# A change to a kernel

A Trainium2 kernel in raw Bass. Each change is traced through the code before it is run; then its result is given, and at the end why.

## The inputs

From the reference program:

~~~python
kernel_name = 'mk_macaron_d4_jaxref_r8_46a4c3'
~~~

The reference program's inputs, by name, type and shape:

~~~text
L0_attn_x: float32 [2, 1024, 128]
L0_attn_log_A: float32 [128]
L0_attn_B_w: float32 [128, 128]
L0_attn_B_b: float32 [128]
L0_attn_C_w: float32 [128, 128]
L0_attn_C_b: float32 [128]
L0_ffn_cn_w1: float32 [128, 128]
L0_ffn_cn_b1: float32 [128]
L0_ffn_cn_w2: float32 [128, 64]
L0_ffn_cn_b2: float32 [64]
L0_ffn_cn_w3: float32 [64, 32]
L0_ffn_cn_b3: float32 [32]
L0_ffn_cn_w4: float32 [32, 1]
L0_ffn_cn_b4: float32 [1]
L0_ffn_gc_w1: float32 [128, 64]
L0_ffn_gc_b1: float32 [64]
L0_ffn_gc_w2: float32 [64, 32]
L0_ffn_gc_b2: float32 [32]
L0_ffn_gc_w3: float32 [32, 1]
L0_ffn_gc_b3: float32 [1]
L0_ffn_adaptive_range: float32 [1]
L1_attn_Wq: float32 [128, 128]
L1_attn_bq: float32 [128]
L1_attn_Wk: float32 [128, 128]
L1_attn_bk: float32 [128]
L1_attn_Wv: float32 [128, 128]
L1_attn_bv: float32 [128]
L1_attn_Wo: float32 [128, 128]
L1_attn_bo: float32 [128]
L1_ffn_router_w: float32 [128, 8]
L1_ffn_up_w: float32 [7, 128, 512]
L1_ffn_gate_w: float32 [7, 128, 512]
L1_ffn_down_w: float32 [7, 512, 128]
L1_ffn_shared_up_w: float32 [128, 512]
L1_ffn_shared_gate_w: float32 [128, 512]
L1_ffn_shared_down_w: float32 [512, 128]
L2_attn_norm_w: float32 [128]
L2_attn_norm_b: float32 [128]
L2_attn_qkv_w: float32 [384, 128]
L2_attn_qkv_b: float32 [384]
L2_attn_proj_w: float32 [128, 128]
L2_attn_proj_b: float32 [128]
L2_ffn_w1_w: float32 [512, 128]
L2_ffn_w1_s: float32 [512]
L2_ffn_w2_w: float32 [512, 128]
L2_ffn_w2_s: float32 [512]
L2_ffn_h1_w: float32 [512, 512]
L2_ffn_h1_s: float32 [512]
L2_ffn_h2_w: float32 [512, 512]
L2_ffn_h2_s: float32 [512]
L2_ffn_w3_w: float32 [128, 512]
L2_ffn_w3_s: float32 [128]
L3_attn_norm1_w: float32 [128]
L3_attn_norm2_w: float32 [128]
L3_attn_g_wq: float32 [128, 128]
L3_attn_g_kv_down: float32 [128, 32]
L3_attn_g_k_up: float32 [32, 32]
L3_attn_g_v_up: float32 [32, 32]
L3_attn_g_wo: float32 [128, 128]
L3_attn_l_wq: float32 [128, 128]
L3_attn_l_wk: float32 [128, 32]
L3_attn_l_wv: float32 [128, 32]
L3_attn_l_wo: float32 [128, 128]
L3_ffn_Wg: float32 [128, 32]
L3_ffn_W1: float32 [32, 128, 64]
L3_ffn_W2: float32 [32, 64, 128]
L3_ffn_W3: float32 [32, 128, 64]
L3_ffn_Ws1: float32 [128, 128]
L3_ffn_Ws2: float32 [128, 128]
L3_ffn_Ws3: float32 [128, 128]
~~~

## The kernel

This version passes the check below. Parts that the changes do not touch are left out, as marked.

~~~python
from contextlib import ExitStack
import numpy as np
import concourse.bass as bass
from concourse import mybir
ALU = mybir.AluOpType
ACT = mybir.ActivationFunctionType
AX = mybir.AxisListType
F32 = mybir.dt.float32
BF16 = mybir.dt.bfloat16
U16 = mybir.dt.uint16
I32 = mybir.dt.int32
P = 128
# ... lines 13 to 16 left out
CH = 512
NC = N // CH
TPC = CH // P
# ... lines 20 to 55 left out
class Core:
    def __init__(self, nc, ctx):
        self.nc, self.ctx = nc, ctx
# ... lines 59 to 66 left out
        self.zero = self.sb(ctx, "zero", [P, 8 * ROW])
# ... lines 68 to 71 left out
        self.psum = ctx.enter_context(nc.psum_tensor("psum", [P, 8, CH], F32))
    def sb(self, ctx, name, shape, dt=F32):
# ... lines 74 to 90 left out
    def constant_products(self, pe, bank, n, at=0, wide=2 * P):
        for _ in range(n):
            pe.matmul(self.psum[:, bank, at:at + wide], self.c("ident"), self.const[:, 0:wide], start=True, stop=True, skip_group_check=True)
# ... lines 94 to 96 left out
class LayerNorm:
    BANKS = (6, 7)
    def __init__(self, core, ctx, tag, banks=BANKS, ahead=0, call=None):
        self.k = core
        self.call = call
        self.banks = banks
# ... lines 103 to 109 left out
        self.xnT_ready = core.sem(ctx, tag + "xnT_ready")
        if call is not None:
            self.joined = core.sem(ctx, tag + "joined")
    def join(self, v, c):
        if self.call is None:
# ... lines 115 to 119 left out
    def statistics(self, v, c):
        k = self.k
        tiles = range(TPC * c, TPC * (c + 1))
        if self.call is not None:
# ... lines 124 to 136 left out
    def vector(self, v):
        self.statistics(v, self.ahead)
        for c in range(self.ahead, NC):
            if c + 1 < NC:
                self.statistics(v, c + 1)
            self.normalise(v, c)
# ... lines 143 to 150 left out
    def tensor(self, pe, c):
        k = self.k
        if c >= 2:
            pe.wait_ge(self.xnT_ready, c - 1)
        for t in range(TPC):
            if c >= self.ahead:
                pe.wait_ge(self.xn_ready, TPC * (c - self.ahead) + t + 1)
            ins = pe.transpose(k.psum[:, self.banks[c % len(self.banks)], t * P:(t + 1) * P], k.xn[:, TPC * c + t, :], k.c("ident"))
        ins.then_inc(self.turned, 1)
    def scalar(self, act, c):
        k = self.k
        act.wait_ge(self.turned, c + 1)
        act.activation(k.xnT[:, c * CH:(c + 1) * CH], k.psum[:, self.banks[c % len(self.banks)], :], ACT.Copy).then_inc(self.xnT_ready, 1)
class Ahead:
    def __init__(self, core, ctx, tag, src, dst, behind=None, rms_eps=None, grow=None, eps=LN_EPS):
# ... lines 166 to 213 left out
class FrontNorm:
    def __init__(self, core, ctx, tag, on_scalar=False, places=PLACES, banks=None, by_vector=()):
        self.k = core
        self.places = places
        self.banks = banks
        self.by_vector = by_vector
        self.minus = core.sb(ctx, tag + "minus", [P, NT]) if on_scalar else None
# ... lines 221 to 224 left out
        self.rstd_ready = core.sem(ctx, tag + "rstd_ready") if on_scalar else self.root_ready
        if on_scalar:
            self.minus_step = core.sem(ctx, tag + "minus_step")
        self.xn_ready = core.sem(ctx, tag + "xn_ready")
        if by_vector:
            self.xn_by_vector = core.sem(ctx, tag + "xn_by_vector")
        self.turned = core.sem(ctx, tag + "turned")
        self.xnT_ready = core.sem(ctx, tag + "xnT_ready")
    def tiles(self, p):
        return range(TPC * self.places[p], TPC * (self.places[p] + 1))
    def source(self, p, i):
        k = self.k
        if self.banks is None:
            return k.x[:, TPC * self.places[p] + i, :]
        return k.psum[:, self.banks[p], i * P:(i + 1) * P]
    def wait_rows(self, eng, p, n=TPC):
        if p in self.by_vector:
            eng.wait_ge(self.xn_by_vector, TPC * self.by_vector.index(p) + n)
# ... lines 243 to 251 left out
    def pool(self, g, p):
# ... lines 253 to 257 left out
        minus = self.minus is not None and p not in self.by_vector
# ... lines 259 to 266 left out
    def vector(self, v, p, from_x=False):
        k = self.k
        v.wait_ge(self.var_ready, TPC * (p + 1))
        v.wait_ge(self.root_ready, p + 1)
        done = self.xn_by_vector if p in self.by_vector else self.xn_ready
        for i, t in enumerate(self.tiles(p)):
            src = k.x[:, t, :] if from_x else self.source(p, i)
            v.tensor_scalar(k.xn[:, t, :], src, k.meanvar[:, t, 0:1], k.rstd[:, t:t + 1],
                            ALU.subtract, ALU.mult).then_inc(done, 1)
    def scalar(self, act, p):
        k = self.k
        act.wait_ge(self.rstd_ready, p + 1)
        for i, t in enumerate(self.tiles(p)):
            act.activation(k.xn[:, t, :], self.source(p, i), ACT.Identity, bias=self.minus[:, t:t + 1],
                           scale=k.rstd[:, t:t + 1]).then_inc(self.xn_ready, 1)
# ... lines 282 to 287 left out
    def copy(self, act, p, bank, total=None):
        k = self.k
        act.wait_ge(self.turned, p + 1)
        act.activation(k.xnT[:, p * CH:(p + 1) * CH], k.psum[:, bank, :], ACT.Copy, accum_out=total).then_inc(self.xnT_ready, 1)
# ... lines 292 to 304 left out
        a, _ = L0_COLS[name]
# ... lines 306 to 308 left out
def later_loads(core, sp, dram, loads, sorted_x, routed_y, cleared, shared_load):
# ... lines 310 to 314 left out
    for call in range(2):
        for rows in (sorted_x[call], routed_y[call][0:sorted_x[call].shape[0], :]):
            K, W = rows.shape[0] // (8 * P), 8 * rows.shape[1]
            zeros = core.zero[:, 0:W].unsqueeze(1).broadcast_to([P, K, W])
            sp.dma_start(rows.rearrange("(k p r) w -> p k (r w)", p=P, r=8), zeros).then_inc(cleared, 16)
def front_stage(core, w0, w0_in, w0_rest, first, later, tag):
# ... lines 321 to 323 left out
    L2_BANK, L3_BANK, CTX_BANK = 4, 6, 7
    TAIL_BANK = (4, 5, 7, 6)
# ... lines 326 to 328 left out
    HALF = P // 2
    def w(name, rows=P):
        a, n = L0_COLS[name]
        return w0[0:rows, a:a + n]
    with ExitStack() as ctx:
# ... lines 334 to 340 stand in the diff
        hid2 = core.sb(ctx, tag + "hid2", [P, NC // 2, CH])
        hid3 = core.sb(ctx, tag + "hid3", [64, NC // 2, CH])
        gate = core.sb(ctx, tag + "gate", [P, NC, CH])
        prod = core.sb(ctx, tag + "prod", [P, NC, CH])
        halves = core.sb(ctx, tag + "halves", [P, NC, CH])
# ... lines 346 to 388 left out
        def latest(eng, cyc, p):
            call, i = divmod(cyc, CYCLES)
            if i == 0:
                eng.wait_ge(norms[2 * call].xnT_ready, p + 1)
# ... lines 393 to 419 left out
        def _(v):
# ... lines 421 to 426 left out
                s.chain(v.tensor_reduce(behind[:, :], core.c("earlier"), AX.X, ALU.add))
# ... lines 428 to 438 left out
            def decay_row():
                v.wait_ge(decay_ready, 1)
                s.chain(v.tensor_scalar(decay[:, :], decay[:, :], 0.5, 0.5, ALU.mult, ALU.add))
                v.tensor_scalar(decays[:, :], core.zero[:, 0:CH], decay[:, 0:1], None, ALU.add).then_inc(decays_ready, 1)
# ... lines 443 to 508 left out
            v.memset(core.zero[:, :], 0.0).then_inc(core.zero_set, 1)
# ... lines 510 to 528 left out
            joined_statistics(2)
            joined_statistics(3)
            scan(0)
            scan(1)
            scanned_statistics(0)
# ... lines 534 to 539 stand in the diff
            norms[2].vector(v, 3)
            shifts(1)
            first_cycle(3)
            middle_cycle(4)
            last_cycle(5)
# ... lines 545 to 552 left out
        def _(pe):
# ... lines 554 to 559 left out
            def layer2(cyc, q):
                for p in (2 * q, 2 * q + 1):
                    pe.wait_ge(hid1_ready, cyc * NC + p + 1)
                    if cyc == CYCLES:
                        pe.wait_ge(kept, TAIL_BANK.index(L2_BANK + q) + 1)
# ... lines 565 to 567 left out
            def layer3(cyc, q):
                a, _ = L0_COLS["cn_w3"]
                pe.wait_ge(hid2_ready, cyc * PAIRS + q + 1)
                if cyc == CYCLES:
                    pe.wait_ge(kept, TAIL_BANK.index(L3_BANK + q) + 1)
                if L3_BANK + q == CTX_BANK:
# ... lines 574 to 582 left out
            def global_layer(call, i):
                name, rows, cols, src = (("gc_w1", 128, 64, ctx_sum), ("gc_w2", 64, 32, g1), ("gc_w3", 32, 128, g2))[i]
                dst = core.psum[0:cols, CTX_BANK, NB * i:NB * (i + 1)]
# ... lines 586 to 589 left out
                pe.wait_ge(norms[2 * call].xnT_ready, NC)
                if call:
                    pe.wait_ge(kept, TAIL_BANK.index(CTX_BANK) + 1)
# ... lines 593 to 619 left out
            def open_with_x(call, p):
                cyc = CYCLES * (call + 1) - 1
                bank = TAIL_BANK[p]
# ... lines 623 to 627 left out
                    pe.wait_ge(kept, p + 1)
                pe.matmul(core.psum[:, bank, :], core.c("ident"), x_of(p), start=True, stop=False, skip_group_check=True)
            def add_output(cyc, p):
                pe.wait_ge(out_ready, outs(cyc, p))
                for t in range(TPC):
# ... lines 633 to 638 stand in the diff
            def output_bias(p):
                row = w("C_b", 1).unsqueeze(1).broadcast_to([1, TPC, D])
                norms[1].wait_rows(pe, p)
                pe.matmul(core.psum[:, TAIL_BANK[p], :].rearrange("p (t d) -> p t d", d=D), core.c("ones")[0:1, :], row,
                          start=False, stop=False, skip_group_check=True)
            def output_product(p):
                pe.wait_ge(h_ready, p + 1)
                for t in range(TPC):
                    ins = pe.matmul(core.psum[:, TAIL_BANK[p], t * P:(t + 1) * P], h[:, p, t * P:(t + 1) * P], w("C_wT"),
# ... lines 648 to 660 stand in the diff
            head(0)
            cycle(1)
            layer4(1, 1)
            cycle(2)
            pe.wait_ge(w0_rest, 16)
# ... lines 666 to 669 left out
            add_output(2, 0)
            open_with_x(0, 1)
            add_output(2, 1)
            open_with_x(0, 2)
            add_output(2, 2)
# ... lines 675 to 694 stand in the diff
            layer1(3, 0)
            layer1(3, 1)
            norms[2].turn(pe, 2, 2)
            norms[2].turn(pe, 3, 3)
# ... lines 699 to 711 left out
            core.constant_products(pe, SCAN_BANK[0], 4)
        @block.scalar
        def _(act):
            def global_net(call, layer):
                act.wait_ge(ctx_pe, 3 * call + layer + 1)
                if layer == 0:
                    ins = act.activation(g1[:, :], core.psum[0:64, CTX_BANK, 0:NB], ACT.Gelu, bias=w("gc_b1", 64), scale=SUMS)
                elif layer == 1:
                    ins = act.activation(g2[:, :], core.psum[0:32, CTX_BANK, NB:2 * NB], ACT.Gelu, bias=w("gc_b2", 32))
                else:
                    act.wait_ge(half_ready, 2)
                    ins = act.activation(gth[:, :], core.psum[:, CTX_BANK, 2 * NB:3 * NB], ACT.Tanh, bias=half_b[:, 1:2], scale=0.5)
# ... lines 724 to 737 left out
            def sums_of(p):
                return ctx_sum[:, p:p + 1]
            def keep(call, p):
                if call == 0:
                    norms[2].wait_rows(act, p)
                else:
                    act.wait_ge(back, NC + LAST.index(p) + 1)
                    if p in NEXT:
                        act.wait_ge(norms[3].var_ready, TPC * (NEXT.index(p) + 1))
                act.activation(x_of(p), core.psum[:, TAIL_BANK[p], :], ACT.Copy).then_inc(kept, 1)
# ... lines 748 to 778 left out
            norms[0].copy(act, 0, 0, sums_of(0))
            norms[0].copy(act, 1, 1, sums_of(1))
            act.wait_ge(w0_in, 16)
            gelu1(0, 0)
            norms[0].copy(act, 2, 2, sums_of(2))
            gelu1(0, 1)
            norms[0].copy(act, 3, 3, sums_of(3))
# ... lines 786 to 791 left out
            norms[1].copy(act, 0, SCAN_BANK[0])
            norms[1].scalar(act, 1)
            input_bias(0)
            norms[1].copy(act, 1, SCAN_BANK[1])
            norms[1].scalar(act, 2)
            input_bias(1)
            norms[1].copy(act, 2, SCAN_BANK[2])
            norms[1].scalar(act, 3)
            input_bias(2)
            norms[1].copy(act, 3, SCAN_BANK[3])
# ... lines 802 to 816 stand in the diff
            cycle(5)
            for p in range(NC):
                keep(1, p)
def top1_stage(core, ahead, w1, w1_in, dram_experts, shared, shared_in, sorted_x, routed_y, cleared, scattered, returned, call, tag, later=False, last_work=None):
    nc = core.nc
    E, HT = 8, 4
# ... lines 823 to 833 left out
    with ExitStack() as ctx:
        ln = LayerNorm(core, ctx, tag, ahead=ahead)
# ... lines 836 to 923 left out
        def _(act):
# ... lines 925 to 953 left out
            if last_work is not None:
                last_work(act)
        @block.tensor
        def _(pe):
            pe.wait_ge(w1_in, 16)
            def logits(c):
                pe.wait_ge(ln.xnT_ready, c + 1)
# ... lines 961 to 969 left out
            def shared_gate(n):
                c, j = divmod(n if n < SHARED else n - BLOCKS, HT)
                xc = core.xnT[:, c * CH:(c + 1) * CH]
                if n == 0:
                    pe.wait_ge(shared_in, 16)
                if n >= 2:
                    pe.wait_ge(silu_ready, n - 1)
                pe.matmul(core.psum[:, GATE[n % 2], :], shared[:, GATE_AT + j * P:GATE_AT + (j + 1) * P], xc, start=True, stop=True).then_inc(gate_pe, 1)
            def shared_upper(n):
                c, j = divmod(n if n < SHARED else n - BLOCKS, HT)
                xc = core.xnT[:, c * CH:(c + 1) * CH]
                if 2 <= n < EARLY + 2:
                    pe.wait_ge(upper_ready, n - 1)
                elif n >= EARLY + 2:
                    hid_done(pe, n - 2)
                pe.matmul(core.psum[:, UP[n % 2], :], shared[:, UP_AT + j * P:UP_AT + (j + 1) * P], xc, start=True, stop=True).then_inc(up_pe, 1)
            def shared_up(n):
                shared_gate(n)
                shared_upper(n)
# ... lines 989 to 1018 left out
            def down(k, e):
                pe.wait_ge(hidT_ready, k + 1)
                pe.wait_ge(out_read, FRONT + k - 1)
                for j in range(HT):
                    ins = pe.matmul(core.psum[:, DOWN[(FRONT + k) % 2], 0:D], block_hidT[:, k % 2, j * P:(j + 1) * P], weights(e, DOWN_AT + j * P, D),
                                    start=(j == 0), stop=(j == HT - 1))
# ... lines 1025 to 1040 stand in the diff
                shared_up(n)
            shared_down(1)
            shared_down(2)
            pe.wait_ge(table_ready, 1)
            pe.wait_ge(experts_in, 16 * (E - 1))
# ... lines 1046 to 1065 left out
            core.constant_products(pe, HIDT, 9 if later else 3)
# ... lines 1067 to 1176 left out
def mlp_stage(core, w2, w2_in, tag, ahead, norms, call=None):
    nc = core.nc
    HT = 4
# ... lines 1180 to 1193 left out
    with ExitStack() as ctx:
        ln = LayerNorm(core, ctx, tag, ahead=ahead, call=call)
# ... lines 1196 to 1256 left out
        def _(act):
# ... lines 1258 to 1268 left out
            def keep(u, p, which, read_by):
                for j in range(HALF):
                    act.wait_ge(product_pe, multiplied(u, p, j))
                    if u and read_by is not None:
                        act.wait_ge(summed, sum_of(u - 1, read_by, j))
                    dst = kept[:, which, j, :] if which < 2 else result(u, HALF + j, 1)
                    act.activation(dst, core.psum[:, BANK_A + j, :], ACT.Copy).then_inc(kept_ready, 1)
            def gelu(u, row, side, which=None):
                scale = ("sh1", "sh2")[u // 2]
                for j in range(HALF):
                    dst = result(u, HALF * row + j, side)
                    if which is None:
# ... lines 1281 to 1286 left out
            for u in range(UNITS):
                keep(u, P1, 0, C11)
                gelu(u, 0, 0, C11)
                keep(u, P6, 1, C21)
                keep(u, P5, 2, None)
# ... lines 1292 to 1295 left out
        def _(pe):
            pe.wait_ge(w2_in, 16)
            ln.tensor(pe, 0)
            for c in range(NC):
                pe.wait_ge(ln.xnT_ready, c + 1)
# ... lines 1301 to 1372 left out
            core.constant_products(pe, BANK_A, 11 if call is not None else 6)
        @block.vector
        def _(v):
# ... lines 1376 to 1379 left out
            if call is not None:
# ... lines 1381 to 1393 left out
            for c in range(NC):
                for j in range(HT):
                    n = c * HT + j
                    if call is not None and n == 1:
                        ln.statistics(v, 2)
                    if call is not None and n == 2:
# ... lines 1400 to 1468 left out
class Norm:
    BANKS = (6, 7)
    def __init__(self, core, ctx, tag, src, dst, rms=False, eps=LN_EPS, ahead=0, grow=None):
# ... lines 1472 to 1480 left out
        self.xnT_ready = core.sem(ctx, tag + "xnT_ready")
# ... lines 1482 to 1500 left out
    def vector(self, v):
        self.statistics(v, self.ahead)
        for c in range(self.ahead, NC):
            if c + 1 < NC:
                self.statistics(v, c + 1)
            self.normalise(v, c)
# ... lines 1507 to 1522 left out
    def tensor(self, pe, c):
        k = self.k
        if c >= 2:
            pe.wait_ge(self.xnT_ready, c - 1)
# ... lines 1527 to 1531 left out
    def scalar(self, act, c, gain=1.0, bias=0.0):
        k = self.k
        act.wait_ge(self.turned, c + 1)
        act.activation(k.xnT[:, c * CH:(c + 1) * CH], k.psum[:, self.BANKS[c % 2], :], ACT.Identity, bias=bias, scale=gain).then_inc(self.xnT_ready, 1)
class Stacks:
    PARTS = 3
    GUARDS = slice(96, 96 + PARTS)
    def __init__(self, core, ctx, tag, sems, scratch, rows, key_shape, ring, ahead, pair=1):
# ... lines 1540 to 1548 left out
    def blank(self, sp, zero, blanked):
        unused = slice(self.PARTS ** 2 * HD, P)
        k = self.ks[unused, :, :, :].rearrange("r s h t -> r (s h t)") if len(self.ks.shape) == 4 else self.ks[unused, :, :].rearrange("r s t -> r (s t)")
        for rows in (self.qs[unused, :, :, :, :].rearrange("r s f h t -> r (s f h t)"), k):
            dst = rows.bitcast(F32).rearrange("r (n c) -> r n c", c=CH)
            sp.dma_start(dst, zero[unused, 0:CH].unsqueeze(1).broadcast_to(dst.shape)).then_inc(blanked, 16)
# ... lines 1555 to 1567 left out
        step, odd = divmod(c, self.pair)
# ... lines 1569 to 1597 left out
    def scalar(self, act, p):
        for i, step in enumerate(self.steps):
            source = self.stacks.last[i]
            if p:
                act.wait_ge(self.rest_ready[i], p)
                source = self.rest[i]
            elif step >= 2:
                act.wait_ge(self.spilled[i][step % 2], 16 * (self.stacks.PARTS, self.stacks.pair)[i] * (step // 2))
            act.activation(self.parts[i][:, p, step % 2, :], source, ACT.Copy).then_inc(self.part_ready[i], 1)
    def vector(self, v, p):
        for i, step in enumerate(self.steps):
            v.wait_ge(self.part_ready[i], p)
            if p > 1:
                v.wait_ge(self.rest_ready[i], p - 1)
            v.tensor_tensor(self.rest[i], self.stacks.last[i] if p == 1 else self.rest[i], self.parts[i][:, p - 1, step % 2, :],
                            ALU.subtract).then_inc(self.rest_ready[i], 1)
# ... lines 1614 to 1618 left out
class Split:
# ... lines 1620 to 1652 left out
    def sync_all(self, sp):
        half = NC // NB
        self.stacks.blank(sp, self.k.zero, self.blanked)
# ... lines 1656 to 1662 left out
class BankSplit:
    PARTS = 3
    def __init__(self, core, ctx, tag, banks, stacks):
        self.k, self.banks, self.stacks = core, banks, stacks
# ... lines 1667 to 1675 left out
    def part(self, act, step, p, i):
# ... lines 1677 to 1682 left out
        act.activation(self.parts[i][:, p, step % 2, :], self.banks[i][step % 2], ACT.Copy).then_inc(self.part_ready[i], 1)
    def subtract(self, pe, step, p, i):
        n = self.banks[i][step % 2].shape[0]
        pe.wait_ge(self.part_ready[i], self.PARTS * step + p)
        pe.matmul(self.banks[i][step % 2], self.minus[0:n, 0:n], self.parts[i][:, p - 1, step % 2, :], start=False, stop=True,
# ... lines 1688 to 1690 left out
    def sync_all(self, sp):
        half = NC // NB
        self.stacks.blank(sp, self.k.zero, self.blanked)
# ... lines 1694 to 1714 left out
    def scalar(self, act):
        act.wait_ge(self.w3_in, 16)
        for f, name in enumerate(("cos", "sin")):
            for g in range(GROUP):
                dst = self.wide[:, f, :, g * GROUP * HD:(g + 1) * GROUP * HD].rearrange("p k (d h) -> p k d h", h=GROUP)
                src = self.w(name).rearrange("p (k d) -> p k d", d=HD).unsqueeze(3).broadcast_to([P, self.TILES, HD, GROUP])
                act.activation(dst, src, ACT.Copy).then_inc(self.wide_ready, 1)
def rope_project_stage(core, w3, w3_in, rope, v_all, stacks, tag):
# ... lines 1723 to 1730 left out
    with ExitStack() as ctx:
        ln = LayerNorm(core, ctx, tag, banks=(NORM_BANK, V_BANK, NORM_BANK, NORM_BANK))
# ... lines 1733 to 1757 left out
        def _(pe):
            def product(c, n):
                i, turned = ORDER[n]
                pe.wait_ge(ln.xnT_ready, c + 1)
# ... lines 1762 to 1766 left out
            def values(c):
                pe.wait_ge(ln.xnT_ready, 2 if c == 0 else c + 1)
# ... lines 1769 to 1773 left out
            for i in range(2):
                pe.matmul(totals[i], core.zero[0:1, 0:P], core.zero[0:1, 0:CH], start=True, stop=True).then_inc(seeded, 1)
# ... lines 1776 to 1790 left out
            pe.wait_ge(ln.xnT_ready, NC - 1)
# ... lines 1792 to 1803 left out
            core.constant_products(pe, NORM_BANK, 8)
# ... lines 1805 to 1884 left out
def attend_guarded_stage(core, late_load, masks, masks_in, v_all, stacks, ones, w_out, w_out_in, b_out, out, tag, norms):
# ... lines 1886 to 1893 left out
    LAG = 2
    SLOTS = 3
    MAX_BANK = (3, 4, 5)
    O_BANK = (6, 7)
# ... lines 1898 to 1947 left out
    with ExitStack() as ctx:
# ... lines 1949 to 2064 left out
        def _(pe):
            pe.wait_ge(masks_in, 16)
            pe.wait_ge(w_out_in, 16)
            pe.matmul(core.psum[:, O_BANK[1], 0:D], b_out[0], b_out[1], start=True, stop=True).then_inc(bias_pe, 1)
            def bank_of(i):
                if i >= len(MAX_BANK):
                    pe.wait_ge(max_read, i - len(MAX_BANK) + 1)
# ... lines 2072 to 2077 stand in the diff
                last = hi == (qt + 1) * P
                for k, hh in enumerate(range(h0, h0 + heads)):
                    end = k == heads - 1
                    ins = by_quarters(pe, bank[:, k * wide:(k + 1) * wide], qs[0:ROWS, n % RING, qt // KPH, hh, qt % KPH * P:(qt % KPH + 1) * P], ks[0:ROWS, n % RING, hh, lo:hi],
                                      start=k == 0, stop=end and not last)
# ... lines 2083 to 2097 left out
            def scores(n, u):
# ... lines 2099 to 2105 left out
                if count >= SLOTS:
                    pe.wait_ge(probs_ready, count - SLOTS + 1)
                bank = core.psum[:, count % SLOTS, :]
# ... lines 2109 to 2170 left out
            core.constant_products(pe, MAX_BANK[0], 3)
            for b in range(BLOCKS - LAG, BLOCKS):
                values(GROUPS - 1, b)
            core.constant_products(pe, MAX_BANK[0], 1)
            turn(GROUPS - 1, 1)
            core.constant_products(pe, MAX_BANK[0], 1)
            pe.wait_ge(o_ready, 2 * GROUPS)
            project_turn(NC - 1, O_BANK[1])
            core.constant_products(pe, MAX_BANK[0], 1)
            project(NC - 1, O_BANK[0])
        @block.scalar
        def _(act):
            def exps(n, u):
# ... lines 2184 to 2189 left out
                src = core.psum[:, count % SLOTS, 0:heads * wide].rearrange("p (h q) -> p h q", q=wide)
# ... lines 2191 to 2284 left out
def attend_causal_stage(core, masks, masks_in, v_all, stacks, w_out, w_out_in, out, tag, norms):
# ... lines 2286 to 2292 left out
    LAG = 2
    SLOTS = 3
    O_BANK = (6, 7)
# ... lines 2296 to 2312 left out
    with ExitStack() as ctx:
# ... lines 2314 to 2319 left out
        keep = core.sb(ctx, tag + "keep", [P, P])
# ... lines 2321 to 2371 left out
        def _(pe):
            pe.wait_ge(w_out_in, 16)
            def scores(n, u):
# ... lines 2375 to 2379 left out
                if count >= SLOTS:
                    pe.wait_ge(probs_ready, count - SLOTS + 1)
                for hh in range(h0, h0 + heads):
                    bank, off = place(hh, heads, wide, count % SLOTS)
                    end = hh == h0 + heads - 1 or place(hh + 1, heads, wide, count % SLOTS)[0] != bank
# ... lines 2385 to 2443 left out
                values(GROUPS - 1, b)
            core.constant_products(pe, 0, 1)
            turn(GROUPS - 1, 1)
            core.constant_products(pe, 0, 1)
            pe.wait_ge(o_ready, 2 * GROUPS)
# ... lines 2449 to 2455 stand in the diff
                b, h0, heads = units[u]
                half, kt, at, wide, diagonal = blocks[b]
                count = n * UNITS + u
                if u == first_unit[b] and n * BLOCKS + b >= PROBS:
                    act.wait_ge(pv_pe, n * BLOCKS + b - PROBS + 1)
                act.wait_ge(score_pe, count + 1)
                at_bank = 2 * (count % SLOTS)
# ... lines 2463 to 2484 left out
        def _(v):
# ... lines 2486 to 2490 left out
            def mask_probs(n, b):
                v.wait_ge(probs_ready, n * UNITS + first_unit[b + 1])
                part = probs[:, (n * BLOCKS + b) % PROBS, :, 0:P]
                v.tensor_tensor(part, part, keep[:, :].unsqueeze(1).broadcast_to([P, G, P]), ALU.mult).then_inc(masked, 1)
# ... lines 2495 to 2505 left out
            v.tensor_scalar(keep[:, :], mask("past_query"), -1.0, None, ALU.is_ge).then_inc(keep_ready, 1)
# ... lines 2507 to 2541 left out
def attend_band_stage(core, masks, masks_in, v_all, stacks, window, w_out, w_out_in, out, also, tag):
# ... lines 2543 to 2550 left out
    REACH = SUB + window
# ... lines 2552 to 2556 left out
    LAG = 2
    SLOTS = 2
    TURN_BANK, Y_BANK, O_BANK = 4, 5, 6
    PROJECT = {GPB * UNITS + 1: 0, GPB * UNITS + 4: 1}
    with ExitStack() as ctx:
# ... lines 2562 to 2567 left out
        keep = core.sb(ctx, tag + "keep", [P, REACH])
# ... lines 2569 to 2613 left out
        def _(pe):
            def scores(step):
# ... lines 2616 to 2618 left out
                if step >= SLOTS:
                    pe.wait_ge(probs_ready, step - SLOTS + 1)
                for i in range(PER_UNIT):
                    for j in range(4):
# ... lines 2623 to 2625 left out
                        dst = core.psum[rows, step % SLOTS * PER_UNIT + i, 0:WIDE].rearrange("p (h q) -> p h q", q=REACH)
# ... lines 2627 to 2665 left out
            def project(c, bank):
                pe.wait_ge(oT_ready, c + 1)
                for t in range(TPC):
                    ins = pe.matmul(core.psum[:, bank, t * P:(t + 1) * P], core.xnT[:, c * CH + t * P:c * CH + (t + 1) * P], w_out, start=True, stop=True)
                ins.then_inc(y_pe, 1)
# ... lines 2671 to 2676 stand in the diff
                    values(step - LAG)
                if u == 0 and n:
                    turn(n - 1, 0)
                if u == 2 and n:
                    turn(n - 1, 1)
                if step in PROJECT:
                    c = PROJECT[step]
                    pe.wait_ge(o_ready, 2 * GPB - 1 + c)
                    project_turn(c, TURN_BANK)
# ... lines 2686 to 2696 left out
            project_turn(NC - 2, TURN_BANK)
# ... lines 2698 to 2704 left out
        def _(act):
# ... lines 2706 to 2714 left out
            for step in range(STEPS):
# ... lines 2716 to 2719 left out
                src = core.psum[:, step % SLOTS * PER_UNIT:(step % SLOTS + 1) * PER_UNIT, 0:WIDE]
# ... lines 2721 to 2727 left out
                if step - 1 in PROJECT:
                    copy_turned(PROJECT[step - 1], TURN_BANK)
            copy_o(GROUPS - 1, 1)
            copy_turned(NC - 2, TURN_BANK)
            copy_turned(NC - 1, 0)
        @block.vector
        def _(v):
# ... lines 2735 to 2752 left out
            for j in range(SUBS):
                rows = slice(SUB * j, SUB * (j + 1))
                v.tensor_scalar(keep[rows, :], masks[rows, a + SUB * j:a + SUB * j + REACH], -1.0, None, ALU.is_ge).then_inc(keep_ready, 1)
# ... lines 2756 to 2758 left out
            for step in range(STEPS):
# ... lines 2760 to 2762 left out
                v.tensor_tensor(part, part, keep[:, :].unsqueeze(1).broadcast_to([P, PER_UNIT * G, REACH]), ALU.mult).then_inc(masked, 1)
# ... lines 2764 to 2776 left out
def channels_stage(core, w4, w4_in, xr, tag, norms):
# ... lines 2778 to 2780 left out
    S_BANK, M_BANK = (4, 5), (6, 7)
# ... lines 2782 to 2784 left out
    with ExitStack() as ctx:
        last = LayerNorm(core, ctx, tag + "x_", ahead=NC - 1)
        ln = Norm(core, ctx, tag, core.xn, xr, ahead=NC - 1)
# ... lines 2788 to 2824 left out
        def _(pe):
            pe.wait_ge(w4_in, 16)
            def score(t):
                pe.wait_ge(qk_ready, t + 1)
                ins = pe.matmul(core.psum[:, S_BANK[t // KT], 0:D], qk[:, t, 0, :], qk[:, t, 1, :], start=t % KT == 0, stop=t % KT == KT - 1)
                if t % KT == KT - 1:
# ... lines 2831 to 2836 stand in the diff
                if c >= 2:
                    pe.wait_ge(v_ready, c - 1)
                pe.matmul(core.psum[:, 2 + c % 2, :], w("vT"), core.xnT[:, c * CH:(c + 1) * CH], start=True, stop=True).then_inc(v_pe, 1)
                for t in range(TPC * c, TPC * (c + 1)):
# ... lines 2841 to 2860 left out
            core.constant_products(pe, S_BANK[0], 3)
        @block.scalar
        def _(act):
# ... lines 2864 to 2868 left out
            for b in range(NB):
                act.wait_ge(most_ready, b + 1)
                act.activation(prob[:, b, :], core.psum[:, S_BANK[b], 0:D], ACT.Exp, bias=most[:, b:b + 1], scale=SCALE,
# ... lines 2872 to 2876 left out
        def _(v):
# ... lines 2878 to 2889 left out
            for b in range(NB):
                v.wait_ge(score_pe, b + 1)
                s.chain(v.tensor_reduce(most[:, b:b + 1], core.psum[:, S_BANK[b], 0:D], AX.X, ALU.max))
# ... lines 2893 to 2908 left out
def top4_stage(core, ahead, w5, w5_in, dram_experts, dram_factor, tag, norm=None, last_work=None, dram_out=None):
# ... lines 2910 to 2915 left out
    LAG = EARLY - NC
# ... lines 2917 to 2920 left out
    SLOTS, FACTORS, PRODS, HIDS = 6, 3, LAG + 2, 4
    LOGITS, RANKS, TOTALS, TURNED = 3, 3, 2, 2
    def g_bank(n):
        return 4 + 2 * (n % 2)
# ... lines 2925 to 2933 left out
    with ExitStack() as ctx:
        ln = LayerNorm(core, ctx, tag, banks=(0, 1), ahead=ahead)
# ... lines 2936 to 2947 left out
        before = core.sb(ctx, tag + "before", [P, P])
# ... lines 2949 to 2951 left out
        slot = core.sb(ctx, tag + "slot", [P, SLOTS, 3, P])
# ... lines 2953 to 2970 left out
        slot_in = [core.sem(ctx, f"{tag}slot_in{s}") for s in range(SLOTS)]
# ... lines 2972 to 2982 left out
        if dram_out is not None:
            stored = core.sem(ctx, tag + "stored")
        if last_work is not None:
# ... lines 2986 to 3010 left out
        def _(sp):
            def weights(pair):
                if pair >= SLOTS:
                    sp.wait_ge(down_pe, (pair - SLOTS + 2) * NC)
                sp.dma_start(slot[:, pair % SLOTS, :, :], dram_experts[pair]).then_inc(slot_in[pair % SLOTS], 16)
# ... lines 3016 to 3022 left out
            for pair in range(SLOTS):
# ... lines 3024 to 3031 left out
            for pair in range(PAIRS):
                if pair + FACTORS < PAIRS:
                    factors(pair + FACTORS)
                if pair + SLOTS < PAIRS:
                    weights(pair + SLOTS)
            if dram_out is not None:
                out = dram_out.rearrange("(t p) d -> p t d", p=P)
# ... lines 3039 to 3043 left out
        def _(act):
            def evacuate(n):
# ... lines 3046 to 3048 left out
                act.activation(silu[:, n % 2, :], core.psum[:, g_bank(n), :], ACT.Silu).then_inc(silu_ready, 1)
# ... lines 3050 to 3066 left out
            if last_work is not None:
                last_work(act, wide_made)
        @block.tensor
        def _(pe):
            pe.wait_ge(w5_in, 16)
            wa, wn = L3_COLS["router"]
            def logits(c):
                pe.wait_ge(ln.xnT_ready, c + 1)
# ... lines 3075 to 3090 left out
            def up(n):
                c, pair = chunk_of(n), pair_of(n)
                sl = shared[:, :, :] if pair < 0 else slot[:, pair % SLOTS, :, :]
                if n == 0:
                    pe.wait_ge(shared_in, 16)
                elif c == 0:
                    pe.wait_ge(slot_in[pair % SLOTS], 16 * (pair // SLOTS + 1))
# ... lines 3098 to 3100 left out
                pe.matmul(core.psum[:, g_bank(n), :], sl[:, 0, :], xc, start=True, stop=True).then_inc(gate_pe, 1)
# ... lines 3102 to 3106 left out
            def down(n):
# ... lines 3108 to 3111 left out
                else:
                    pe.wait_ge(hid_ready, n - NC + 1)
                    left, weights = hid[:, n % HIDS, :], slot[:, pair % SLOTS, 2, :]
                for t in range(TPC):
                    ins = pe.matmul(core.psum[:, c, t * P:(t + 1) * P], left[:, t * P:(t + 1) * P], weights,
                                    start=pair < 0 and t == 0, stop=False, skip_group_check=True)
                ins.then_inc(down_pe, 1)
# ... lines 3119 to 3124 stand in the diff
            ln.tensor(pe, 2)
            logits(1)
            up(1)
            ln.tensor(pe, 3)
            logits(2)
# ... lines 3130 to 3133 left out
            pe.wait_ge(ln.xnT_ready, NC)
# ... lines 3135 to 3155 left out
            if dram_out is None:
                core.constant_products(pe, g_bank(0), 3)
# ... lines 3158 to 3160 left out
            v.tensor_tensor(before[:, :], core.c("earlier"), core.c("ones"), ALU.subtract).then_inc(before_set, 1)
# ... lines 3162 to 3241 left out
class TurnTable:
# ... lines 3243 to 3245 left out
    def __init__(self, core, ctx, tag, w5, kind):
        self.src = w5[:, L3_COLS[kind + "cos"][0]:L3_COLS[kind + "cos"][0] + 2 * self.TILES * HD]
        self.turn_by = core.sb(ctx, tag + "turn_by", [P, 2, self.TILES, HD * GROUP])
        self.table = core.sb(ctx, tag + "table", [P, self.TILES, 2, self.QK])
    def scalar(self, act, wide_made, nth):
        wide, n = self.turn_by, 2 * self.TILES * HD
        by_tile = self.src.unsqueeze(2).broadcast_to([P, n, GROUP])
        act.activation(wide[:, :, :, :].rearrange("p f k (d h) -> p (f k d) h", h=GROUP), by_tile, ACT.Copy).then_inc(wide_made, 1)
        act.wait_ge(wide_made, nth)
        for f in range(2):
            dst = self.table[:, :, f, :].rearrange("p k (g r) -> p k g r", r=HD * GROUP)
            act.activation(dst, wide[:, f, :, :].unsqueeze(2).broadcast_to([P, self.TILES, self.HN // GROUP, HD * GROUP]), ACT.Copy)
def gqa_project_stage(core, w5, w5_in, table, v_all, stacks, xr, kind, tag):
# ... lines 3259 to 3267 left out
    with ExitStack() as ctx:
        if kind == "g":
# ... lines 3270 to 3279 left out
        sp_ = BankSplit(core, ctx, tag, [[core.psum[0:n, bank, :] for bank in banks] for n, banks in ((D, (4, 6)), (PAIR * VW, (5, 7)))], stacks)
        stacks.last = [sp_.banks[0][(NC - 1) % 2], sp_.banks[1][(NC // PAIR - 1) % 2]]
        both = core.sb(ctx, tag + "both", [P, TPC, 2, QK])
# ... lines 3283 to 3297 left out
        if kind == "g":
# ... lines 3299 to 3308 left out
        QKV_BANK, Q_BANK, K_BANK = (0, 1, 2, 3), (4, 6), (5, 7)
# ... lines 3310 to 3312 left out
        def _(g):
            sp_.pool(g)
            ln.pool(g)
            if kind == "g":
# ... lines 3317 to 3326 left out
        def _(pe):
            pe.wait_ge(w5_in, 16)
            if kind == "g":
                pe.transpose(core.psum[0:LATENT, DOWN_BANK, 0:P], w("g_down"), core.c("ident")).then_inc(down_pe, 1)
                ln.tensor(pe, 0)
                pe.wait_ge(down_ready, 1)
                a = L3_COLS["g_k"][0]
# ... lines 3334 to 3339 stand in the diff
                pe.matmul(core.psum[:, QKV_BANK[t % TPC], 0:WIDE], core.xnT[:, t * P:(t + 1) * P], weights, start=True, stop=True).then_inc(qkv_pe, 1)
            def project(c):
                for t in range(TPC * c, TPC * (c + 1)):
                    project_tile(t)
            def turn(c):
# ... lines 3345 to 3347 left out
                if c == 1:
                    pe.wait_ge(ln.xnT_ready, NC)
# ... lines 3350 to 3367 left out
            if kind == "l":
                ln.tensor(pe, 0)
            ln.tensor(pe, 1)
            if kind == "g":
# ... lines 3372 to 3385 left out
            for c in range(1, NC - 1):
                subtract(c, 1)
                if c == NC - 2:
                    core.constant_products(pe, QKV_BANK[0], 4, CH - P, P)
                subtract(c, 2)
# ... lines 3391 to 3396 stand in the diff
            gain = w("norm1" if kind == "g" else "norm2")
            def values(k):
                t = 2 * k
                act.wait_ge(turned_by, k + 1)
                bank = QKV_BANK[t % TPC]
# ... lines 3402 to 3419 left out
            if kind == "g":
# ... lines 3421 to 3428 left out
            if kind == "l":
# ... lines 3430 to 3454 left out
            act.activation(early[:, :], core.zero[:, 0:1], ACT.Exp)
        @block.vector
        def _(v):
# ... lines 3458 to 3462 left out
            def products(c, k):
# ... lines 3464 to 3467 left out
                bank = QKV_BANK[2 * k]
# ... lines 3469 to 3517 left out
def build(nc, dram, dram_out):
    with ExitStack() as ctx:
        core = Core(nc, ctx)
# ... lines 3521 to 3534 left out
        scratch = [nc.dram_tensor("scratch_q", (NB, HALVES, GPB * HD, Split.PARTS, GROUP * CH), BF16, kind="Internal").ap(),
                   nc.dram_tensor("scratch_k", (Split.PARTS, NB, P, T), BF16, kind="Internal").ap()]
        scratch3 = [scratch[0], nc.dram_tensor("scratch_k3", (Split.PARTS, NB, 4 * HD, T), BF16, kind="Internal").ap()]
# ... lines 3538 to 3545 left out
        sorted_x = [nc.dram_tensor(f"sorted_x{call}", ((BLOCKS + 2) * P, ROW), F32, kind="Internal").ap() for call in range(2)]
        routed_y = [nc.dram_tensor(f"routed_y{call}", (N + P + BLOCKS * P, D), F32, kind="Internal").ap() for call in range(2)]
        cleared = core.weight_sem(ctx, "cleared")
        core.routed_in = [core.weight_sem(ctx, f"routed_in{c}") for c in range(NC)]
        core.x_in = [core.weight_sem(ctx, f"x_in{c}") for c in range(NC)]
        core.ident_in = core.weight_sem(ctx, "ident_in")
        core.const_in = core.weight_sem(ctx, "const_in")
        w0_rest = core.weight_sem(ctx, "w0_rest")
        shared_in = core.weight_sem(ctx, "shared_in")
        core.doubled = core.weight_sem(ctx, "doubled")
        core.zero_set = core.weight_sem(ctx, "zero_set")
        core.mhalf_set = core.weight_sem(ctx, "mhalf_set")
        core.numbered = core.weight_sem(ctx, "numbered")
# ... lines 3559 to 3580 left out
        factors = nc.dram_tensor("factors", (32, N), F32, kind="Internal").ap()
        xr = core.sb(ctx, "gl_xr", [P, NT, D])
        tables = {kind: TurnTable(core, ctx, kind + "p_", w5, kind) for kind in "gl"}
        def latent_norm(ctx):
            return Ahead(core, ctx, "gp_n_", core.x, xr, grow=1.0 + RMS_EPS, eps=LN_EPS * RMS_EPS)
        def both_tables(act, wide_made):
            for i, kind in enumerate("gl"):
                tables[kind].scalar(act, wide_made, i + 1)
# ... lines 3589 to 3591 left out
        for kind in "gl":
            with ExitStack() as actx:
                v_all = core.sb(actx, kind + "_v_all", [P, NT, 32])
                tag, ring = (("ga_", 3), ("la_", 4))[kind == "l"]
                stacks = Stacks(core, actx, tag, sems[tag], scratch3, (P, 2 * 4 * HD), [T], ring, 1, pair=2)
                gqa_project_stage(core, w5, w5_in, tables[kind].table, v_all, stacks, xr, kind, kind + "p_")
                if kind == "g":
# ... lines 3599 to 3601 left out
        top4_stage(core, 0, w5, w5_in, dram["experts3"], factors, "t2_", dram_out=dram_out)
# ... lines 3603 to 3636 left out
        both = np.concatenate([w, shared[None]])
# ... lines 3638 to 3698 left out
def kernel(**inputs):
# ... lines 3700 to 3703 left out
    dram = {k[:-5]: nc.dram_tensor(k, v.shape, mybir.dt.from_np(v.dtype), kind="ExternalInput").ap() for k, v in arrays.items()}
    out = nc.dram_tensor("out_dram", (NB, T, D), F32, kind="ExternalOutput").ap()
# ... lines 3706 to 3708 left out
~~~

## The check

Each version is built for the chip and then run in the instruction-level simulator with its race detector on. The run must end, and the outputs must be finite and agree with the reference within bounds. A version can fail by a data race, a semaphore race, a deadlock, NaN or inf, wrong values, a read of memory that it has not written, or a refusal by the build. The simulator fills memory that was never written with NaN and refuses most reads of bytes that still belong to an earlier tile.

## Change 1, to the kernel above

~~~diff
--- before.py
+++ after.py
@@ -334,7 +334,7 @@
         NEXT = (0, 2)
         norms = [FrontNorm(core, ctx, tag + "n0_"),
                  FrontNorm(core, ctx, tag + "n1_", on_scalar=True, banks=TAIL_BANK),
-                 FrontNorm(core, ctx, tag + "n2_", on_scalar=True, banks=TAIL_BANK, by_vector=(2, 3)),
+                 FrontNorm(core, ctx, tag + "n2_", on_scalar=True, banks=TAIL_BANK, by_vector=(1, 2, 3)),
                  FrontNorm(core, ctx, tag + "n3_", places=[PLACES[p] for p in NEXT], banks=[TAIL_BANK[p] for p in NEXT])]
         half = core.sb(ctx, tag + "half", [P, P])
         hid1 = core.sb(ctx, tag + "hid1", [P, NC, CH])
@@ -534,6 +534,7 @@
             scan(2)
             scanned_statistics(1)
             scan(3)
+            norms[2].vector(v, 1)
             scanned_statistics(2)
             scanned_statistics(3)
             norms[2].vector(v, 2)
@@ -633,6 +634,9 @@
                     ins = pe.matmul(core.psum[:, TAIL_BANK[p], t * P:(t + 1) * P], out(p)[:, t * P:(t + 1) * P], half[:, :],
                                     start=False, stop=True, skip_group_check=True)
                 ins.then_inc(back, 1)
+            def zero_products(n):
+                for _ in range(n):
+                    pe.matmul(core.psum[:, CTX_BANK, 0:2 * P], core.zero[:, 0:P], core.zero[:, P:3 * P], start=True, stop=True)
             def input_product(p):
                 pe.wait_ge(norms[1].xnT_ready, p + 1)
                 pe.matmul(core.psum[:, SCAN_BANK[p], :], w("B_wT"), out(p), start=True, stop=True).then_inc(bx_pe, 1)
@@ -648,13 +652,14 @@
                                     start=False, stop=True, skip_group_check=True)
                 ins.then_inc(y_pe, 1)
             pe.wait_ge(core.zero_set, 1)
-            for _ in range(5):
-                pe.matmul(core.psum[:, CTX_BANK, 0:2 * P], core.zero[:, 0:P], core.zero[:, P:3 * P], start=True, stop=True)
+            zero_products(6)
             pe.wait_ge(core.ident_in, 16)
             norms[0].turn(pe, 0, 0)
+            zero_products(1)
             pe.wait_ge(w0_in, 16)
             layer1(0, 0)
             norms[0].turn(pe, 1, 1)
+            zero_products(1)
             layer1(0, 1)
             norms[0].turn(pe, 2, 2)
             norms[0].turn(pe, 3, 3)
@@ -675,20 +680,20 @@
             open_with_x(0, 3)
             add_output(2, 3)
             norms[1].turn(pe, 0, SCAN_BANK[0])
+            output_bias(0)
             input_product(0)
             norms[1].turn(pe, 1, SCAN_BANK[1])
+            output_bias(1)
             input_product(1)
             norms[1].turn(pe, 2, SCAN_BANK[2])
-            output_bias(0)
             output_product(0)
             input_product(2)
+            output_bias(2)
             norms[1].turn(pe, 3, SCAN_BANK[3])
-            output_bias(1)
             output_product(1)
             input_product(3)
-            output_bias(2)
+            output_bias(3)
             output_product(2)
-            output_bias(3)
             norms[2].turn(pe, 0, 0)
             output_product(3)
             norms[2].turn(pe, 1, 1)
@@ -802,15 +807,14 @@
             input_bias(3)
             norms[2].scalar(act, 0)
             norms[2].copy(act, 0, 0, sums_of(0))
-            norms[2].scalar(act, 1)
             norms[2].copy(act, 1, 1, sums_of(1))
+            keep(0, 0)
             gelu1(3, 0)
-            keep(0, 0)
             gelu1(3, 1)
+            norms[2].copy(act, 2, 2, sums_of(2))
             keep(0, 1)
-            norms[2].copy(act, 2, 2, sums_of(2))
+            norms[2].copy(act, 3, 3, sums_of(3))
             keep(0, 2)
-            norms[2].copy(act, 3, 3, sums_of(3))
             keep(0, 3)
             head(3)
             cycle(4)
@@ -1025,16 +1029,19 @@
                 ins.then_inc(down_pe, 1)
             ln.tensor(pe, 0)
             ln.tensor(pe, 1)
+            pe.wait_ge(ln.xnT_ready, 1)
+            shared_gate(0)
+            shared_upper(0)
             logits(0)
             logits(1)
             ln.tensor(pe, 2)
             ln.tensor(pe, 3)
             logits(2)
             logits(3)
-            shared_gate(0)
+            shared_gate(1)
             ranks()
-            shared_upper(0)
-            for n in range(1, 2 * HT):
+            shared_upper(1)
+            for n in range(2, 2 * HT):
                 shared_up(n)
             shared_down(0)
             for n in range(2 * HT, SHARED):
@@ -2072,6 +2079,8 @@
                 return core.psum[:, MAX_BANK[i % len(MAX_BANK)], :]
             def max_unit(i, n, unit):
                 qt, lo, hi, h0, heads = unit
+                if 3 <= i < 12:
+                    core.constant_products(pe, SLOTS - 1, 1)
                 pe.wait_ge(stack_in[n % RING], STACK * (n // RING + 1))
                 bank = bank_of(i)
                 wide = hi - lo
@@ -2449,7 +2458,7 @@
             project_turn(NC - 1, O_BANK[1])
             core.constant_products(pe, 0, 1)
             project(NC - 1, O_BANK[0])
-            core.constant_products(pe, 0, 1)
+            core.constant_products(pe, 0, 3)
         @block.scalar
         def _(act):
             def exps(n, u):
@@ -2671,6 +2680,8 @@
             for step in range(STEPS):
                 n, u = divmod(step, UNITS)
                 scores(step)
+                if step == 0:
+                    core.constant_products(pe, TURN_BANK, 2)
                 if step == LAG:
                     core.constant_products(pe, TURN_BANK, 4)
                 if step >= LAG:
@@ -2831,6 +2842,8 @@
                     ins.then_inc(score_pe, 1)
             ln.tensor(pe, 0)
             for c in range(NC):
+                if c + 1 == NC - 1:
+                    core.constant_products(pe, S_BANK[1], 5)
                 if c + 1 < NC:
                     ln.tensor(pe, c + 1)
                 pe.wait_ge(ln.xnT_ready, c + 1)
@@ -3119,6 +3132,8 @@
             if dram_out is not None:
                 core.constant_products(pe, g_bank(0), 7)
             ln.tensor(pe, 0)
+            if dram_out is not None:
+                core.constant_products(pe, g_bank(0), 2)
             ln.tensor(pe, 1)
             logits(0)
             up(0)
@@ -3334,6 +3349,8 @@
                 pe.matmul(core.psum[:, UP_BANK, 0:3 * VW], down_turned[:, :], w5[0:LATENT, a:a + 3 * VW], start=True, stop=True).then_inc(up_pe, 1)
             def project_tile(t):
                 pe.wait_ge(ln.xnT_ready, t // TPC + 1)
+                if t >= TPC and t % 2 == 0:
+                    core.constant_products(pe, QKV_BANK[0], 2, CH - P, P)
                 if t >= TPC:
                     pe.wait_ge(turned_by, (t - TPC) // 2 + 1)
                     pe.wait_ge(v_ready, (t - TPC) // 2 + 1)
@@ -3391,6 +3408,7 @@
                 if c == NC - 2:
                     core.constant_products(pe, QKV_BANK[0], 6, CH - P, P)
                 turn(c + 1)
+            core.constant_products(pe, QKV_BANK[0], 3 if kind == "l" else 1, CH - P, P)
         @block.scalar
         def _(act):
             act.wait_ge(w5_in, 16)
~~~

### Trace

1. The hunks in order.
- `norms[2]`: `by_vector` goes from (2, 3) to (1, 2, 3). Touches `xn_by_vector`, `xn_ready`, and the `minus` column.
- Vector queue: `norms[2].vector(v, 1)` after `scan(3)`. Reads bank `TAIL_BANK[1]` = 5, writes `xn` tiles 8..11.
- PE: `zero_products(n)` on bank 7; 6 at the start instead of 5, then 1 after each of two turns.
- PE: `output_bias(0..3)` issued earlier; banks 4, 5, 7, 6.
- ACT: `norms[2].scalar(act, 1)` removed; `keep` and `copy` reordered.
- top1: gate and upper 0 before the logits, gate 1 before `ranks()`.
- Constant products: guarded (bank 2), causal tail (bank 0), band (bank 4), channels (bank 5), top4 (bank 4), project (bank 0, columns 384..511).

2. Counts of `xn_by_vector`. `wait_rows` uses `TPC * self.by_vector.index(p) + n`. For p = 1, 2, 3 the full waits are 4, 8, 12. The vector queue now runs p = 1, then 2, then 3, four increments each, so the values are 4, 8, 12 in the same order. For p = 0 the rows come from `norms[2].scalar(act, 0)`, which waits `rstd_ready` 1. The pool drops the `minus` work for p = 1 through `p not in self.by_vector`; nothing printed reads `minus` tiles 8..11 after the removal of the scalar call. The rest of `pool` is left out.

3. Can `vector(v, 1)` wait for something behind it? It waits `var_ready` 8 and `root_ready` 2. `scanned_statistics(0)` and `(1)` are both ahead of it on the same queue, and the roots need no printed later vector work. Its write to `xn` tiles 8..11 must follow the PE reads of `norms[1].turn(pe, 1, ...)`. Chunk 1 of the scan follows `input_product(1)`, which waits `norms[1].xnT_ready` 2, which `copy` gives after `turned` 2. That closes the overwrite if `scan(1)` waits for its input, whose lines are left out; tiles 4..7 and 12..15 are written under the same chain.

4. Bank 5 while vector reads it. PE's last write there is `output_product(1)`, the product that the statistics of chunk 1 measure. ACT's `keep(0, 1)` calls `norms[2].wait_rows(act, 1)`, now `xn_by_vector` 4. So the two readers cannot meet, and the Trainium skill's bank rule, which counts read against read, is kept here.

5. Does the new ACT order lock against PE? ACT: scalar 0, copy 0, copy 1, keep 0, gelu 0, gelu 1, copy 2, keep 1, copy 3, keep 2, keep 3. PE: turn 0, `output_product(3)`, turn 1, `layer1(3, 0)`, `layer1(3, 1)`, turn 2, turn 3. Copy 1 needs turn 1, which needs the vector's four rows and `h_ready` 4 before it; `scan(3)` precedes those rows and `input_bias(3)` precedes scalar 0. Copy 2 needs turn 2, behind `layer1(3, 1)`, which needs at most copies 0 and 1. No cycle. `kept` still rises for p = 0, 1, 2, 3, matching `TAIL_BANK.index(...) + 1` for banks 4, 5, 7, 6.

6. Output biases. `output_bias(1)` waits `norms[1].wait_rows(pe, 1)`, already met by the turn of chunk 1; ACT's reads of bank 5 are over when those rows exist. Likewise for 0, 2 and 3. Every bias still precedes its `output_product`, with `start=False`, so it adds onto the open sum; PE order is issue order for PSUM writes by the Trainium skill. No bias waits on a later PE instruction: `norms[1].scalar(act, 3)` follows copy 2, whose turn is ahead of it.

7. Zero products. `zero[:, 0:P]` and `zero[:, P:3 * P]` are covered by the memset behind `core.zero_set`, which PE waits. Bank 7 holds nothing yet: layer 3 and the global layers that use it come later in PE order. The function is defined in the same body before its first call.

8. top1. `shared_gate(0)` waits `shared_in` and now needs chunk 0 of `xnT`; `pe.wait_ge(ln.xnT_ready, 1)` supplies it. `shared_gate(1)` and `shared_upper(1)` have n < 2, so no reuse wait, and write the second bank of each pair. The question is whether `UP[0]`, `GATE[0]` or `GATE[1]` share a bank with the norm (6, 7), the logits or the ranks. Those values are left out, so this stays open. `n` from 2 keeps each n issued once and in order.

9. Guarded stage: `constant_products(pe, SLOTS - 1, 1)` writes bank 2, columns 0..255, for i = 3..11. Bank 2 is also the score slot for count 2. If a score with count 2 were issued before `max_unit(11)`, it would be overwritten. The schedule is left out; a lower bound of 3 matches `bank_of`, whose first wait is at i = 3, so the filler sits in the opening maxima. Not decided by print.

10. Causal tail: bank 0 already takes a product at that place, behind the same waits; two more follow. Band: step 0 writes bank 4, whose first turn needs n ≥ 1 or a PROJECT step, later in PE order. top4: bank 4 is overwritten by `up(0)` with `start=True` afterwards.

11. Channels: at c = 2 the five products hit bank 5. `score(t)` uses `S_BANK[t // KT]`, so bank 5 belongs to the second batch, t ≥ 8, chunks 2 and 3. The qk product of t = 8 needs chunk 2's xnT, whose PE wait follows in the same trip. Then `start=t % KT == 0` at t = 8 clears and overwrites. The readers of bank 5 wait `score_pe` 2. Closed.

12. Project: at t = 4 the products go to bank 0, columns 384..511, before `turned_by` and `v_ready` are waited. ACT's `values(0)` can be reading tile 0 in bank 0 then. The bytes differ if WIDE ≤ 384, which the earlier filler at `CH - P` in this bank presupposes. `start=True` clears bits over the bank, not data, and each tile product is a lone `start=True`, so no sum is lost. By the Trainium skill a PE write and an ACT read of one bank and quadrant at once still collide on silicon. Nothing printed orders them, so whether the simulator objects is the main doubt. The existing filler in that bank also uses the tail columns, which would be pointless were the bank wholly free; this makes a byte-based test likelier, without proving it.

13. Trailing products after the turns use the same columns, with the same doubt and no new one. Each new operand is legal: ident and const in SBUF, width at most 256, output inside one bank.

14. Weighing. The counts, waits and overwrites of the front stage close. The riskiest access is the bank 0 filler in `project_tile`; disjoint columns `CH - P` on keep its data apart, and a bank-conflict report is the failure it could still bring. The bank choices in top1 and guarded come next, both undecided by print. The forecast is a pass, with moderate confidence.

Verdict before the run: it passes the check (chance of passing: 68 in 100).

### Result

The version failed with a data race.

~~~text
PsumBankConflict: PSUM bank conflict (core 0): DVE READ(psum) and the earlier PE WRITE(psum) both use PSUM bank 0, partitions 0-31, and nothing orders them: the earlier instruction is PE instruction #6706 and engine DVE is only synchronized with PE instructions through #6698.
Prior Instruction I-18525 :  PE Matmult out=[dt.float32@psum_set+384:[[4096, 128], [1, 128]]] in=[dt.float32@const_set:[[544, 128], [1, 128]], dt.float32@const_set:[[544, 128], [1, 128]]] start_tensor_calc=True stop_tensor_calc=True tile_size=(128, 128) tile_position=(0, 0) 
Current Instruction I-18771 : DVE TensorTensor wait:S[gp_qkv_pe]>=2 out=[dt.float32@gp_both_set:[[1280, 128], [1, 640]]] in=[dt.float32@psum_set:[[4096, 128], [512, 2], [1, 320]], dt.float32@gp_table_set:[[2560, 128], [1, 640]]] op=AluOpType.mult  update:S[gp_turned_by]++1
~~~

## Trying a fix

Step 12 found this fault in `project_tile`: PE #6706 writes columns from 384 of bank 0, while the DVE multiply behind `gp_qkv_pe` >= 2 reads banks 0 and 1 and only then raises `gp_turned_by`. The filler needs both waits first, and the bank that tile t overwrites.

~~~diff
--- before.py
+++ after.py
@@ -3350,9 +3350,9 @@
             def project_tile(t):
                 pe.wait_ge(ln.xnT_ready, t // TPC + 1)
-                if t >= TPC and t % 2 == 0:
-                    core.constant_products(pe, QKV_BANK[0], 2, CH - P, P)
                 if t >= TPC:
                     pe.wait_ge(turned_by, (t - TPC) // 2 + 1)
                     pe.wait_ge(v_ready, (t - TPC) // 2 + 1)
+                    if t % 2 == 0:
+                        core.constant_products(pe, QKV_BANK[t % TPC], 2, CH - P, P)
                 pe.matmul(core.psum[:, QKV_BANK[t % TPC], 0:WIDE], core.xnT[:, t * P:(t + 1) * P], weights, start=True, stop=True).then_inc(qkv_pe, 1)
             def project(c):
~~~

The two waits already free `QKV_BANK[t % TPC]` for the tile product, so they free it for the filler too. A fixed bank 0 would fail at t = 6, where it holds tile 4. The following `start=True` product overwrites only its own columns, and no count changes. The remaining risk is the trailing filler on bank 0 after the turns, likely ordered as the older fillers are, and later stages that the first run did not reach. Chance of passing: 84 in 100.

The patched version passed the check.

The run confirms that the filler, moved below the two waits and onto `QKV_BANK[t % TPC]`, meets no live reader and that no other fault shows in the simulator; the patched version was not run on a chip. The patch cures the fault. It gives up the overlap: the filler no longer fills the wait for `turned_by` and `v_ready`. The forecast's remark on how the trailing filler is ordered was a guess at left-out lines.

## Why change 1 failed

The columns of the filler and of the read are disjoint, but the deciding rule, stated in the message and in the Trainium skill's PSUM page, counts bank and partitions, not bytes. Before the change, `project_tile` wrote a bank again only after the `turned_by` and `v_ready` waits for the tile last held there.

A chip would be harmed whenever the two overlap: that page measured error 1004 and mostly wrong reads, disjoint columns included.

The trace in hindsight. Step 12 found the access but weighed it wrongly. It wrote "Nothing printed orders them", then let disjoint columns and "The existing filler in that bank also uses the tail columns" make "a byte-based test likelier". That assumed the older filler overlaps live readers, which was never checked. The PSUM page's rule to guard "by **bank × quadrant**", not by address, should have settled it.

The step named only scalar's `values(0)`. Vector's `bank = QKV_BANK[2 * k]` in `products`, with the PE wait on `turned_by` below the filler, pointed to the reader in the message. `values(k)` waits `turned_by` k + 1, so it is likely a second pair.

Step 14 rightly names a bank-conflict report as the failure still possible, but repeats the error by letting columns that "keep its data apart" outweigh it in the forecast.

Step 13's "same doubt" over the trailing products, and the open bank questions of steps 8 and 9, concern lines the patched version still has, and the simulator accepted it. Step 11's "t ≥ 8" rests on a `KT` that is not printed.

To carry over. When a filler matmul is added to a PSUM bank in use, check on each trip that every other engine's read or write of that bank, in the partition quadrants that the filler writes, is ordered before the filler or after it; unused columns give no protection.
